# A change to a kernel

A Trainium2 kernel in Tile. Each change is traced through the code before it is run; then its result is given, and at the end why.

## The inputs

The reference program's inputs, by name, type and shape:

~~~text
x: float32 [8, 256, 256]
ctx_1024: float32 [8, 256, 256]
mask_BxS2_bk0: bool [8, 256]
g_xattn: float32 [2]
g_ffn: float32 [2]
L0_xattn_Wq: float32 [256, 256]
L0_xattn_bq: float32 [256]
L0_xattn_Wk: float32 [256, 256]
L0_xattn_bk: float32 [256]
L0_xattn_Wv: float32 [256, 256]
L0_xattn_bv: float32 [256]
L0_xattn_Wp: float32 [256, 256]
L0_xattn_bp: float32 [256]
L0_ffn_router_w: float32 [8, 256]
L0_ffn_router_b: float32 [8]
L0_ffn_W: float32 [8, 256, 512]
L0_ffn_V: float32 [8, 256, 512]
L0_ffn_W_out: float32 [8, 512, 256]
L1_xattn_W_Q: float32 [256, 256]
L1_xattn_b_Q: float32 [256]
L1_xattn_W_K: float32 [256, 256]
L1_xattn_b_K: float32 [256]
L1_xattn_W_V: float32 [256, 256]
L1_xattn_b_V: float32 [256]
L1_xattn_W_O: float32 [256, 256]
L1_xattn_b_O: float32 [256]
L1_ffn_gate_w: float32 [16, 256]
L1_ffn_Wg: float32 [16, 1024, 256]
L1_ffn_Wu: float32 [16, 1024, 256]
L1_ffn_Wd: float32 [16, 256, 1024]
L1_ffn_Sg: float32 [512, 256]
L1_ffn_Su: float32 [512, 256]
L1_ffn_Sd: float32 [256, 512]
~~~

## The kernel

This version passes the check below. Parts that the changes do not touch are left out, as marked.

~~~python
from contextlib import ExitStack, nullcontext
import numpy as np
import concourse.bacc as bacc
import concourse.bass as bass
import concourse.tile as tile
from concourse import mybir
from concourse._compat import with_exitstack
from concourse.bass_utils import run_bass_kernel_spmd
from concourse.masks import make_identity
F32 = mybir.dt.float32
BF16 = mybir.dt.bfloat16
I32 = mybir.dt.int32
# ... lines 13 to 16 left out
PSUM = bass.MemoryType.PSUM
DRAM = bass.MemoryType.DRAM
P = 128
B = 8
S = 256
D = 256
H = 16
HD = 16
N = B * S
NT = N // P
# ... lines 27 to 34 left out
class Net:
    def __init__(self, tc, consts):
# ... lines 37 to 41 left out
        self.ones = consts.tile([P, P], BF16, name="ones")
        nc.gpsimd.memset(self.ones, 1.0)
        self.before = consts.tile([P, P], BF16, name="before")
        nc.gpsimd.affine_select(
            out=self.before, in_=self.ones, pattern=[[1, P]], compare_op=ALU.is_gt, fill=0.0,
            base=0, channel_multiplier=-1,
        )
        self.x = consts.tile([P, NT, D], F32, name="x")
# ... lines 50 to 52 left out
        nc.vector.tensor_scalar(self.cols, count, -float(P), None, ALU.add)
        self.tile_no = consts.tile([P, NT], BF16, name="tile_no")
        nc.vector.tensor_copy(self.tile_no, count[:, 0:NT])
        row = self.x[:, 1, 0:NT].bitcast(I32)
        self.row_no = consts.tile([P, NT], BF16, name="row_no")
        nc.gpsimd.iota(row, pattern=[[0, NT]], base=0, channel_multiplier=1)
        nc.vector.tensor_copy(self.row_no, row)
    def copy(self, out, in_):
        self.flip ^= 1
        if self.flip:
# ... lines 63 to 76 stand in the diff
        u = pool.tile([P, n], F32, name=f"{name}_u", bufs=bufs)
        nc.vector.tensor_scalar(a, mv[:, :, 1], EPS, None, ALU.add)
# ... lines 79 to 87 stand in the diff
        for k, t in enumerate(pair):
            last = self.nc.vector.tensor_scalar(
                xn[:, k, :], self.x[:, t, :], mv[:, i + k, 0:1], r[:, i + k : i + k + 1],
                ALU.subtract, ALU.mult,
            )
        return last
    def turn(self, xn, psum, tag, out, copy):
        ps = psum.tile([P, 2, 2, P], F32, name="ln_ps", tag=tag)
        for k in range(2):
            for kc in range(2):
                self.nc.tensor.transpose(ps[:, kc, k, :], xn[:, k, kc * P : (kc + 1) * P], self.ident)
        copy(out, ps.rearrange("p k i q -> p k (i q)"))
    def norm_pair(self, stats, i, pair, xn, psum, tag, out, copy):
        last = self.normed(stats, i, pair, xn)
        self.turn(xn, psum, tag, out, copy)
        return last
    def attend(
        self, n, psum, find_maxima, place_maxima, weigh, values_of, normalise, extra, first=0
    ):
        with self.tc.manual_schedule(engines={mybir.EngineType.PE}):
            for s in range(n + 4):
# ... lines 109 to 120 stand in the diff
                    normalise((s - 5) // 2)
    def weighted(self, work, oT, widen, out):
        nc = self.nc
        den = work.tile([P, 16], F32, name="den")
        nc.vector.reciprocal(den, oT.rearrange("p a b d -> p (a b) d")[:, :, HD])
        o = work.tile([P, 8, 2, HD], F32, name="o_in")
        widen.tensor_tensor(
            o.rearrange("p b a d -> p a b d"), oT[:, :, :, 0:HD],
            den.rearrange("p (a b) -> p a b", a=2).unsqueeze(3).to_broadcast([P, 2, 8, HD]), ALU.mult,
        )
        nc.vector.transpose(out, o.rearrange("p b a d -> p (b a d)"))
    def unordered(self, put, group, puts):
        self.tc.declare_no_dep(put.ins, group=group, reason="other rows")
        self.tc.add_to_no_dep_group(group, put.ins)
        self.wait_for(put, puts)
    def wait_for(self, dma, puts):
        for name in puts:
            self.tc.add_manual_dep(
                dma.ins, name,
                mybir.DependencyInfo(mybir.DependencyClass.Sync, mybir.DependencyReason.DATA),
            )
    def prefix(self, psum, mask, n, tag="a", last=True):
        ps = psum.tile([P, NT, n], F32, name="prefix", tag=tag)
        self.nc.tensor.matmul(ps, self.before, mask, start=True, stop=False)
        for t in range(NT - 1):
            left = NT - 1 - t
            self.nc.tensor.matmul(
                ps[:, t + 1 :, :], self.ones, mask[:, t : t + 1, :].to_broadcast([P, left, n]),
                start=False, stop=last and t == NT - 2,
            )
        return ps
def attention0(net, ctxT, w, tanh_g, load_gates, router, kept, ps_s, kv1):
    tc, nc, x = net.tc, net.nc, net.x
    with ExitStack() as es:
        big = es.enter_context(tc.tile_pool(name="a0_big", bufs=1))
        qT = [kept[0], big.tile([P, S * HD], F32, name="qT")]
        kT = [kept[1], big.tile([P, S * HD], F32, name="kT")]
        v = [t.rearrange("p (k j d) -> p k j d", j=4, d=32) for t in kept[2:]]
        gb = big.tile([P, D], F32, name="gb")
# ... lines 160 to 163 left out
        pp = proj.enter_context(
            tc.tile_pool(name="a0_proj", bufs=1, side="right", reuse_waits="tile")
        )
        wq = pp.tile([P, 2, HD // 2, 32], F32, name="wq")
        wk = pp.tile([P, 2, HD // 2, 32], F32, name="wk")
        wv = pp.tile([P, 2, HD // 2, 32], F32, name="wv")
        bias = pp.tile([P, 34], F32, name="bias")
        xnT = pp.tile([P, 2, N], F32, name="xnT")
        def halves(ap):
            return ap.rearrange("p k (j b s) -> p k j b s", b=2, s=S)
        def load_ctx(bb, kc):
            nc.sync.dma_start(
                halves(ctxT)[:, kc, :, bb, :], halves(w["ctxT"])[:, kc, :, bb, :]
            )
        def load_x(bb):
            rows = lambda a: a.rearrange("p (j b t) d -> p j b t d", b=2, t=2)[:, :, bb, :, :]
            for j in range(4):
                nc.sync.dma_start(
                    rows(x)[:, j], rows(w["x"].rearrange("(t p) d -> p t d", p=P))[:, j]
                )
        nc.sync.dma_start(wv, w["wv0"])
        load_ctx(0, 0)
        load_ctx(0, 1)
# ... lines 187 to 197 stand in the diff
        nc.vector.tensor_copy(ident, net.ident)
        later = big.tile([P, P], BF16, name="later")
        causal = pp.tile([P, P], F32, name="causal")
        nc.gpsimd.memset(causal, 0.0)
        nc.gpsimd.affine_select(
            out=causal, in_=causal, pattern=[[-1, P]], compare_op=ALU.is_ge, fill=NEG,
            base=0, channel_multiplier=1,
        )
        nc.vector.tensor_copy(later, causal)
        def project(wt, src, bb, bias, put):
            for c in range(wt.shape[2]):
                ps = ps_s.tile([P, S], F32, name="proj", tag="s")
                for kc in range(2):
                    for j in range(4):
                        b = 2 * j + bb
                        nc.tensor.matmul(
                            ps[32 * j : 32 * j + 32, :], wt[:, kc, c, :],
                            src[:, kc, b * S : (b + 1) * S], start=kc == 0, stop=kc == 1,
                        )
                put(
                    c, ps, lambda out: nc.scalar.activation(
# ... lines 219 to 235 stand in the diff
            dst = kT[bb].rearrange("p (t c two) -> p t c two", c=HD // 2, two=2)
            lates = {}
            def put(c, ps, copy):
                nc.scalar.activation(
                    dst[:, :, c, 0], ps, AF.Identity, bias=bias[:, 16 + c : 17 + c],
                    scale=bias[:, 32:33],
                )
# ... lines 243 to 254 stand in the diff
                    kT[bb][HD + 1 + i : P : 32, :], w["parity"][i : i + 1, :].partition_broadcast(4)
                )
        def queries(bb):
# ... lines 258 to 264 stand in the diff
            for k0 in range(0, 32, 4):
                ps = ps_s.tile([P, 4, P], F32, name="vtr", tag="s")
                for k in range(4):
                    nc.tensor.transpose(
                        ps[:, k, :], vT[:, (k0 + k) * P : (k0 + k + 1) * P], net.ident
                    )
                net.copy(
# ... lines 272 to 293 stand in the diff
            return pairs
        def turn_norm(pairs):
            for t, xn in pairs:
                net.turn(xn, ps_s, "s", xnT[:, :, t * P : (t + 2) * P], net.copy)
        def find_maxima(u):
            bb, at = u // H, u % H * S
            m = maxima[u // 2 % 2]
            sc = [ps_s.tile([P, 3, P], F32, name="sc", tag="s") for _ in range(4)]
            for lo, n, q0 in ((0, 1, 0), (1, 2, P)):
                for j in range(4):
                    rows = slice(32 * j, 32 * j + 32)
                    nc.tensor.matmul(
                        sc[j][:, lo : lo + n, :], qT[bb][rows, at + q0 : at + q0 + P],
                        kT[bb][rows, at : at + n * P], start=lo == 0, stop=False,
                    )
            for j in range(4):
                nc.tensor.matmul(
                    sc[j][:, 0:3:2, :], ident, later.unsqueeze(1).to_broadcast([P, 2, P]),
                    start=False, stop=True,
                )
            for j in range(4):
                nc.vector.tensor_reduce(
                    m[:, :, 32 * j + HD + 1 + u % 2], sc[j], AX.X, ALU.max, negate=True
                )
        with tc.manual_schedule(engines={mybir.EngineType.PE}):
            ps = ps_s.tile([P, 4, P], F32, name="idle", tag="s")
# ... lines 320 to 337 stand in the diff
        one = es.enter_context(
            tc.tile_pool(name="a0_one", bufs=1, side="right", reuse_waits="tile")
        )
        work = es.enter_context(
            tc.tile_pool(name="a0_work", bufs=2, side="right", reuse_waits="tile")
        )
        wp = one.tile([P, HD // 2, D], F32, name="wp")
        nc.sync.dma_start(wp, w["wp0"])
        oT = [one.tile([P, S * HD // 2], F32, name="oT") for bb in range(2)]
        pTs, oAs = {}, {}
        def place_maxima(g, ps):
            m, bb, at = maxima[g % 2], g // 8, 2 * g % H * S
            both = m.rearrange("p b (j d) -> p b j d", d=32)[:, :, :, HD + 1 : HD + 3]
            nc.vector.tensor_tensor(both[:, 1, :, :], both[:, 1, :, :], both[:, 2, :, :], ALU.min)
            for qt in range(2):
                nc.tensor.transpose(ps[:, qt * P : (qt + 1) * P], m[:, qt, :], net.ident)
            q = qT[bb][:, at : at + 2 * S].rearrange("p (u q) -> p u q", u=2)
            both = ps.unsqueeze(1).to_broadcast([P, 2, S])
            nc.vector.tensor_tensor(q, q, both, ALU.add)
        def weigh(u):
            bb, at = u // H, u % H * S
            sc = [ps_s.tile([P, 3, P], F32, name="scT", tag="s") for _ in range(4)]
            for lo, n, k0 in ((0, 2, 0), (2, 1, P)):
                for j in range(4):
                    rows = slice(32 * j, 32 * j + 32)
                    nc.tensor.matmul(
                        sc[j][:, lo : lo + n, :], kT[bb][rows, at + k0 : at + k0 + P],
                        qT[bb][rows, at + k0 : at + S], start=True, stop=True,
                    )
            pTs[u] = []
            for j in range(4):
                p = work.tile([P, 3, P], F32, name="pT", bufs=9)
                nc.scalar.activation(p, sc[j], AF.Exp, scale=SCALE)
# ... lines 371 to 374 left out
                pTs[u].append(p)
        def values_of(u, o_ps):
            bb, h = u // H, u % H
            pT = pTs.pop(u)
            for kt, (lo, hi) in enumerate(((0, 2), (2, 3))):
                for j in range(4):
                    nc.tensor.matmul(
                        o_ps[32 * j : 32 * j + 32, kt * P :], v[bb][:, 2 * h + kt, j, :],
                        pT[j][:, lo:hi, :], start=kt == 0, stop=kt == 1,
                    )
            if u % 2 == 0:
                oAs[u // 2] = work.tile([P, 2, 2, P], F32, name="oA", tag="2k", bufs=5)
            nc.scalar.copy(
                oAs[u // 2][:, :, u % 2, :].rearrange("p i k -> p k i"),
                o_ps.rearrange("p (k i) -> p k i", i=2),
            )
        def normalise(g):
            bb, at = g // 8, 2 * g % H * S // 2
            oA = oAs.pop(g)
            turned = work.tile([P, 2, 8, 32], F32, name="o_turned", tag="2k", bufs=5)
# ... lines 395 to 397 left out
            net.weighted(work, turned, nc.vector, oT[bb][:, at : at + S])
        def project_out(k):
            bb, tt = divmod(k, 2)
            oT3 = oT[bb].rearrange("p (t c) -> p t c", c=HD // 2)
            ys = [ps_s.tile([P, D], F32, name="y", tag="s") for _ in range(4)]
            for c in range(HD // 2):
                for j in range(4):
                    rows = slice(32 * j, 32 * j + 32)
                    nc.tensor.matmul(
                        ys[j], oT3[rows, tt * P : (tt + 1) * P, c], wp[rows, c, :],
                        start=c == 0, stop=c == HD // 2 - 1,
                    )
            for j in range(4):
                t = 4 * j + k
                if k == 3 or j < 2:
                    nc.vector.scalar_tensor_tensor(
                        x[:, t, :], ys[j], tanh_g, x[:, t, :], ALU.mult, ALU.add
                    )
                else:
                    y = work.tile([P, D], F32, name="y_sb")
                    nc.scalar.activation(y, ys[j], AF.Identity, scale=tanh_g)
                    nc.gpsimd.tensor_tensor(x[:, t, :], x[:, t, :], y, ALU.add)
            router.keep_x(k)
# ... lines 421 to 441 stand in the diff
            2 * H, ps_s, find_maxima, place_maxima, weigh, values_of, normalise, extra, first=2
        )
        with tc.manual_schedule(engines={mybir.EngineType.PE}):
            kv1.fill("vv")
            router.choose(slice(0, 3))
            project_out(3)
            stats[3] = net.norm_stats(work, range(3, NT, 4), 2)
# ... lines 449 to 452 left out
            for args in waiting:
# ... lines 454 to 456 left out
class Router:
    def __init__(self, net, w, consts, dram, tanh_g):
        self.net, self.tanh_g, nc = net, tanh_g, net.nc
# ... lines 460 to 466 left out
        shape = [P, NT, E0]
        self.lg = consts.tile(shape, F32, name="lg")
        self.top = [consts.tile(shape, BF16, name=f"top{k}") for k in range(2)]
        self.sel = consts.tile(shape, BF16, name="sel")
        self.best = [consts.tile([P, NT], F32, name=f"best{k}") for k in range(2)]
        self.wgt = consts.tile(shape, F32, name="wgt")
        nc.gpsimd.memset(self.wgt, 0.0)
        self.key = consts.tile(shape, BF16, name="key")
        self.rest = consts.tile(shape, F32, name="rest")
        self.first = consts.tile([P, NT], BF16, name="first")
# ... lines 477 to 484 left out
        self.tok = consts.tile([P, NT, 2], BF16, name="tok")
        nc.vector.tensor_copy(self.tok[:, :, 0], net.tile_no)
        nc.vector.tensor_scalar(self.tok[:, :, 1], net.row_no, 1.0, None, ALU.add)
    def load(self):
        nc = self.net.nc
        for dst, src in self.loads:
            nc.sync.dma_start(dst, src)
# ... lines 492 to 499 left out
        self.puts = [put.ins.name]
    def keep_x(self, k):
        put = self.net.nc.sync.dma_start(self.sum_rows[:, k:NT:4, :], self.net.x[:, k:NT:4, :])
        self.puts.append(put.ins.name)
    def take_x(self):
        for b in range(B):
# ... lines 506 to 508 left out
    def norm(self, stats, i, pair, pool, psum, tag):
        xn = pool.tile([P, 2, D], F32, name="r_xn", tag="2k", bufs=5)
        xnT = pool.tile([P, 2, 2 * P], F32, name="r_xnT", tag="2k", bufs=5)
        self.net.norm_pair(stats, i, pair, xn, psum, tag, xnT, self.net.nc.scalar.copy)
        both = slice(pair[0], pair[1] + 1, pair[1] - pair[0])
        self.net.nc.sync.dma_start(self.rows[:, both, 0:D], xn)
        return both, xnT, psum, tag
    def logits(self, both, xnT, psum, tag):
        nc = self.net.nc
        ps = psum.tile([P, 2, E0], F32, name="lg_ps", tag=tag)
# ... lines 519 to 527 left out
    def choose(self, quarters):
# ... lines 529 to 533 left out
        shape = part(self.lg).shape
# ... lines 535 to 561 left out
    def place(self, one, work, kv1, psum):
        net, nc = self.net, self.net.nc
        self.work, self.found = work, None
        shape = [P, NT, E0]
        R0 = CAP0 // P
        with net.tc.manual_schedule(engines={mybir.EngineType.PE}):
# ... lines 568 to 573 left out
            slot = one.tile(shape, I32, name="slot")
# ... lines 575 to 599 left out
        net, work, nc = self.net, self.work, self.net.nc
# ... lines 601 to 607 left out
        ps = psum.tile([P, R0, 2], F32, name="idp", tag=tag)
# ... lines 609 to 615 left out
        self.found = nc.vector.scalar_tensor_tensor(
            ids, idf[:, :, 0], float(P), idf[:, :, 1], ALU.mult, ALU.add
        )
# ... lines 619 to 628 left out
    def add(self, e, ids, ys):
# ... lines 630 to 639 left out
class Kv1:
    def __init__(self, net, ctxT, w, kT, v, pool, psum, dram):
        self.net, self.ctxT, self.kT, self.v, self.psum, self.tag = net, ctxT, kT, v, psum, "s"
# ... lines 643 to 647 left out
        self.mask = pool.tile([P, 512], F32, name="mask32")
# ... lines 649 to 657 left out
        for dst, src in self.loads:
# ... lines 659 to 669 left out
        ps = self.psum.tile([P, 512], F32, name="kproj", tag=self.tag)
# ... lines 671 to 681 left out
    def values(self, t):
        nc = self.net.nc
        ps = self.psum.tile([P, D], F32, name="vproj", tag=self.tag)
        for kc in range(2):
            nc.tensor.matmul(
                ps, self.ctxT[:, kc, t * P : (t + 1) * P], self.wv[:, kc, :],
                start=kc == 0, stop=kc == 1,
            )
        nc.scalar.copy(
            self.v[t // 8][:, t % 8, :, 0:HD], ps.rearrange("p (h d) -> p h d", d=HD)
        )
def ffn0(net, w, router, work, nexts, kv1, meanwhile):
    tc, nc = net.tc, net.nc
    with ExitStack() as es:
        pool = lambda name: es.enter_context(
            tc.tile_pool(name=name, bufs=2, space=PSUM, reuse_waits="tile")
        )
        ps_a, ps_h, ps_y = pool("f0_ps_a"), pool("f0_ps_h"), pool("f0_ps_y")
        for e in range(E0):
# ... lines 701 to 728 left out
            for r in range(CAP0 // P):
# ... lines 730 to 735 left out
                y = work.tile([P, D], F32, name="y", bufs=4)
                weighed = nc.vector.tensor_scalar(
                    y, ps, rows[:, r, D + e : D + e + 1], router.tanh_g, ALU.mult, ALU.mult
                )
                ys.append(y)
            router.add(e, ids, ys)
            if e + 2 < E0:
                nexts.append(router.find_tokens(e + 2, ps_a, "a"))
            if e < 2:
                with tc.issue_after(weighed.ins):
                    meanwhile(ps_a, "a")
        kv1.psum, kv1.tag = ps_a, "a"
        with tc.issue_after(product.ins):
            kv1.fill("k" * 16 + "v" * NT)
def biases1(net, w, tanh_g, one, psum, tag):
# ... lines 751 to 753 left out
    gb = one.tile([P, D], F32, name="gb1")
    nc.sync.dma_start(bq, w["bq1"])
    nc.sync.dma_start(wo, w["wo1"])
    nc.sync.dma_start(gb, w["bo1"].partition_broadcast(P))
# ... lines 758 to 764 left out
    nc.sync.dma_start(mask8, w["mask"].rearrange("a b -> (a b)").partition_broadcast(P))
    nc.sync.dma_start(which, w["which"])
    some = one.tile([P, B], F32, name="some")
    scale = one.tile([P, 2, B], F32, name="q_scale")
    keep = one.tile([P, 2, B], F32, name="some_rows")
    bqs = one.tile([P, B, 2, 2], F32, name="bqs")
    nc.vector.tensor_reduce(some, mask8.rearrange("p (b k) -> p b k", b=B), AX.X, ALU.min)
    nc.vector.tensor_scalar(some, some, -1.0, 1.0, ALU.mult, ALU.add)
    bq2 = bq.rearrange("p (i two) -> p i two", two=2)
    for k in range(2):
        nc.vector.tensor_scalar(scale[:, k, :], some, which[:, k : k + 1], None, ALU.mult)
        nc.vector.tensor_scalar(keep[:, k, :], some, which[:, 2 + k : 3 + k], None, ALU.max)
        nc.vector.tensor_tensor(
            bqs[:, :, :, k], bq2[:, :, k].unsqueeze(1).to_broadcast([P, B, 2]),
            keep[:, k, :].unsqueeze(2).to_broadcast([P, B, 2]), ALU.mult,
        )
    ps = psum.tile([P, D], F32, name="gb_ps", tag=tag)
    for kc in range(2):
        nc.tensor.matmul(ps, wide[:, kc, :], wo[:, kc, :], start=kc == 0, stop=kc == 1)
    nc.vector.tensor_tensor(gb, gb, ps, ALU.add)
    nc.vector.tensor_scalar(gb, gb, tanh_g, None, ALU.mult)
    yield wo, gb, scale, bqs
def attention1(net, w, tanh_g, kT, v, biases, router, last, ps_s):
    tc, nc, x = net.tc, net.nc, net.x
    with ExitStack() as es:
        pool = lambda name, bufs, **kw: es.enter_context(
            tc.tile_pool(name=name, bufs=bufs, reuse_waits="tile", **kw)
        )
        one = pool("a1_one", 1)
        work = pool("a1_work", 2)
        wq = one.tile([P, 2, 2, P], F32, name="wq1")
        nc.sync.dma_start(wq, w["wq1"])
        wo, gb, scale, bqs = biases
        maxima = [one.tile([P, 2, P], F32, name=f"maxima{i}") for i in range(2)]
# ... lines 799 to 805 stand in the diff
            for i, b in enumerate(batches):
                stats[b] = found, 2 * i
        def normalise_x(b):
            t = 2 * b
            found, i = stats.pop(b)
            xnTs[b] = work.tile([P, 2, S], F32, name="xnT1")
            last = net.norm_pair(
                found, i, (t, t + 1), work.tile([P, 2, D], F32, name="xn1"), ps_s,
                "s", xnTs[b], nc.scalar.copy,
            )
            for k in range(2):
                nc.gpsimd.tensor_tensor(x[:, t + k, :], x[:, t + k, :], gb, ALU.add)
            return last
        def project(b, i):
            if i == 0:
                qTs[b] = work.tile([P, 4, S], F32, name="qT1")
            ps = ps_s.tile([P, S], F32, name="qproj", tag="s")
            for kc in range(2):
                nc.tensor.matmul(
                    ps, wq[:, kc, i, :], xnTs[b][:, kc, :], start=kc == 0, stop=kc == 1
                )
            late = work.tile([P, S], F32, name="q_late")
            for k, out in enumerate((qTs[b][:, 2 * i, :], late)):
                nc.scalar.activation(
                    out, ps, AF.Identity, bias=bqs[:, b, i, k : k + 1],
                    scale=scale[:, k, b : b + 1],
                )
            nc.vector.stream_shuffle(
                qTs[b][:, 2 * i + 1, :], late, list(range(16, 32)) + [0] + [1] * 15
            )
        def find_maxima(u):
            b, ch = divmod(u, 4)
            q, k = qTs[b], kT[ch // 2][:, ch % 2, b * S : (b + 1) * S]
            m = maxima[u // 2 % 2]
            sc = [ps_s.tile([P, 2, S], F32, name="sc1", tag="s") for _ in range(4)]
            for qt in range(2):
                for r in range(4):
                    rows = slice(32 * r, 32 * r + 32)
                    nc.tensor.matmul(
                        sc[r][:, qt, :], q[rows, ch, qt * P : (qt + 1) * P],
                        k[rows, :], start=True, stop=True,
                    )
            for r in range(4):
# ... lines 849 to 857 stand in the diff
                        project(0, 1)
                elif ch == 1:
                    normalise_x(b + 1)
                else:
                    project(b + 1, ch - 2)
        def place_maxima(g, ps):
            m = maxima[g % 2]
            for qt in range(2):
                nc.tensor.transpose(ps[:, qt * P : (qt + 1) * P], m[:, qt, :], net.ident)
            q = qTs[g // 2][:, 2 * g % 4 : 2 * g % 4 + 2, :]
            both = ps.unsqueeze(1).to_broadcast([P, 2, S])
            nc.vector.tensor_tensor(q, q, both, ALU.add)
        def weigh(u):
            b, ch = divmod(u, 4)
            q, k = qTs[b], kT[ch // 2][:, ch % 2, b * S : (b + 1) * S]
            sc = [ps_s.tile([P, 2, S], F32, name="scT1", tag="s") for _ in range(4)]
# ... lines 874 to 881 left out
            for r in range(4):
                p = work.tile([P, 2, S], F32, name="pT1", bufs=11)
                nc.scalar.activation(p, sc[r], AF.Exp, scale=SCALE)
                pTs[u].append(p)
        def values_of(u, o_ps):
            b, ch = u // 4, u % 4
            pT = pTs.pop(u)
            for kt in range(2):
                for r in range(4):
                    nc.tensor.matmul(
                        o_ps[32 * r : 32 * r + 32, :], v[b // 4][:, 2 * b % 8 + kt, 4 * ch + r, :],
                        pT[r][:, kt, :], start=kt == 0, stop=kt == 1,
                    )
            if u % 2 == 0:
                oAs[u // 2] = work.tile([P, 2, S], F32, name="oA1", bufs=2)
            nc.scalar.copy(oAs[u // 2][:, u % 2, :], o_ps)
        def normalise(g):
            b, i = divmod(g, 2)
            oA = oAs.pop(g)
# ... lines 901 to 904 left out
            oTs[b, i] = work.tile([P, S], F32, name="oT1", bufs=4)
            net.weighted(work, turned, nc.gpsimd, oTs[b, i])
        def project_out(b):
            y = ps_s.tile([P, 2, D], F32, name="y1", tag="s")
# ... lines 909 to 914 left out
            nc.vector.scalar_tensor_tensor(
                x[:, 2 * b : 2 * b + 2, :], y, tanh_g, x[:, 2 * b : 2 * b + 2, :],
                ALU.mult, ALU.add,
            )
        router.take_x()
        with tc.manual_schedule(engines={mybir.EngineType.PE}):
            find_stats((0,))
# ... lines 922 to 951 stand in the diff
            last.score((B - 2, B - 1), ps_s)
            last.fill(3)
class Last:
    def __init__(self, net, w, dram, one, few, xnT, tanh_g, out):
        self.net, self.w, self.one, self.few = net, w, one, few
        self.tanh_g, self.out = tanh_g, out
        nc = net.nc
# ... lines 959 to 967 left out
        self.scores = one.tile([P, NT, E1], F32, name="scores")
        self.table = dram.tile([N, ROW], F32, name="table")
        diff = few.tile([P, P], I32, name="diff", bufs=1)
        self.same = one.tile([P, P], BF16, name="same")
        nc.gpsimd.iota(diff, pattern=[[1, P]], base=P, channel_multiplier=-1)
        nc.vector.tensor_scalar(diff, diff, E1 - 1, None, ALU.bitwise_and)
        nc.vector.tensor_scalar(self.same, diff, 0.0, None, ALU.is_equal)
        self.ident = one.tile([P, P], BF16, name="ident1")
        nc.vector.tensor_copy(self.ident, net.ident)
# ... lines 977 to 985 stand in the diff
            self.st[0], 2 * (b - self.st[1]), (2 * b, 2 * b + 1), self.rows[b][:, :, 0:D], psum, "s",
            self.xnT[:, :, b * S : (b + 1) * S], self.net.nc.scalar.copy,
        )
        if self.shared is None:
            self.shared = self.share(psum)
    def score(self, batches, psum):
        nc, few = self.net.nc, self.few
        t0, n = 2 * batches[0], 2 * len(batches)
        shape = [P, n, E1]
        lg = psum.tile(shape, F32, name="lg1", tag="s")
        for i in range(n):
            t = t0 + i
            for kc in range(2):
                nc.tensor.matmul(
                    lg[:, i, :], self.xnT[:, kc, t * P : (t + 1) * P], self.wg[:, kc, :],
                    start=kc == 0, stop=kc == 1,
                )
        s = self.scores[:, t0 : t0 + n, :]
        top = few.tile([P, n], F32, name="top1")
        nc.vector.tensor_reduce(top, lg, AX.X, ALU.max)
        nc.vector.tensor_tensor(s, lg, top.unsqueeze(2).to_broadcast(shape), ALU.subtract)
        nc.scalar.activation(s, s, AF.Exp)
        nc.vector.tensor_reduce(top, s, AX.X, ALU.add)
        nc.vector.reciprocal(top, top)
        nc.vector.tensor_tensor(s, s, top.unsqueeze(2).to_broadcast(shape), ALU.mult)
        table = self.table.rearrange("(t p) c -> p t c", p=P)
        for i, b in enumerate(batches):
            rows = self.rows.pop(b)
            nc.gpsimd.tensor_copy(rows[:, :, D:ROW], s[:, 2 * i : 2 * i + 2, :])
            nc.sync.dma_start(table[:, 2 * b : 2 * b + 2, :], rows)
    def share(self, psum):
        nc, few, x = self.net.nc, self.few, self.net.x
        out = self.out.rearrange("(t p) d -> p t d", p=P)
        for blk in range(N // 512):
            hT = few.tile([P, FS // P, 512], F32, name="shT")
            for f in range(FS // P):
                g = psum.tile([P, 512], F32, name="sg_ps", tag="s")
                u = psum.tile([P, 512], F32, name="su_ps", tag="s")
                for dst, wt in ((g, self.sg), (u, self.su)):
                    for kc in range(2):
                        nc.tensor.matmul(
                            dst, wt[:, kc, f * P : (f + 1) * P],
# ... lines 1028 to 1030 left out
                        if kc == 1 and dst is u:
                            act = few.tile([P, 512], F32, name="sact")
# ... lines 1033 to 1035 left out
            for i in range(4):
                t = 4 * blk + i
                y = psum.tile([P, D], F32, name="sy", tag="s")
                for f in range(FS // P):
# ... lines 1040 to 1043 left out
                    if f == 3:
                        o = few.tile([P, D], F32, name="so", bufs=4)
                        nc.vector.scalar_tensor_tensor(
                            o, y, self.tanh_g, x[:, t, :], ALU.mult, ALU.add
                        )
                        put = nc.sync.dma_start(out[:, t, :], o)
                        self.puts.append(put.ins.name)
                    if f % 2:
                        yield
    def fill(self, n):
        for _ in range(n):
            next(self.shared, None)
    def choose(self, one, psum):
        self.list = one
        with self.net.tc.manual_schedule(engines={mybir.EngineType.PE}):
# ... lines 1059 to 1062 left out
            self.nexts.append(self.find_tokens(1, psum, "s"))
            self.fill(96)
    def find_places(self, one, psum):
        net, few, same = self.net, self.few, self.same
        nc = net.nc
        sT = one.tile([P, 2, P], F32, name="sT")
        ps = psum.tile([P, 2, P], F32, name="sT_ps", tag="s")
# ... lines 1070 to 1103 left out
        above = few.tile([P, 1], F32, name="above")
# ... lines 1105 to 1109 left out
        ps = psum.tile([P, 2, 2, P], F32, name="m_ps", tag="s")
# ... lines 1111 to 1114 left out
        ps = ps.rearrange("p k h (t e) -> p k (h t) e", e=E1)
# ... lines 1116 to 1119 left out
        ps = net.prefix(psum, sel.rearrange("p t k e -> p t (k e)"), 2 * E1, "s", last=False)
# ... lines 1121 to 1130 left out
        shape = [P, NT, E1]
        at = one.tile(shape, F32, name="at1")
# ... lines 1133 to 1147 left out
    def find_tokens(self, e, psum, tag):
        net, few = self.net, self.list
# ... lines 1150 to 1155 left out
        ps = psum.tile([P, 2, 2], F32, name="idp1", tag=tag)
# ... lines 1157 to 1173 left out
    def experts(self):
        net, w, out = self.net, self.w, self.out
        tc, nc = net.tc, net.nc
        with ExitStack() as es:
            pool = lambda name, **kw: es.enter_context(
                tc.tile_pool(name=name, bufs=2, reuse_waits="tile", **kw)
# ... lines 1180 to 1238 left out
def network(ctx, tc, w, out):
    nc = tc.nc
    consts = ctx.enter_context(tc.tile_pool(name="consts", bufs=1))
    dram = ctx.enter_context(tc.tile_pool(name="dram", bufs=1, space=DRAM))
    net = Net(tc, consts)
    tanh_g = consts.tile([P, 2, 2], F32, name="tanh_g")
# ... lines 1245 to 1249 left out
    values = ExitStack()
    with ExitStack() as right, ExitStack() as left:
        pool = lambda es, name, bufs=1, **kw: es.enter_context(
            tc.tile_pool(name=name, bufs=bufs, reuse_waits="tile", **kw)
# ... lines 1254 to 1260 left out
        with ExitStack() as psum:
            ps_s = pool(psum, "a0_ps_s", 8, space=PSUM)
# ... lines 1263 to 1273 left out
    one, few = pool(ctx, "f1_one", side="right"), pool(ctx, "f1_few", 2, side="right")
    last = Last(net, w, dram, one, few, k1[0], tanh_g[:, 1, 1:2], out)
    with ExitStack() as psum:
        ps_s = pool(psum, "a1_ps_s", 8, space=PSUM)
# ... lines 1278 to 1362 left out
~~~

## The check

Each version is built for the chip and then run in the instruction-level simulator with its race detector on. The run must end, and the outputs must be finite and agree with the reference within bounds. A version can fail by a data race, a semaphore race, a deadlock, NaN or inf, wrong values, a read of memory that it has not written, or a refusal by the build. The simulator fills memory that was never written with NaN and refuses most reads of bytes that still belong to an earlier tile. Tile gives a tile its slot at its first write; tiles of one tag take their slots in the order in which the code first writes them, while other ready work may be reordered; a deadlock over slots is found when the kernel is built. The race detector takes semaphore waits and drains, with what follows from them, as order. Queue order serves between TensorE's matmuls and transposes, except in the row-tile case below; on another engine it does not order a compute instruction's write after an earlier compute instruction's read, whatever the distance. It also counts as data races, when nothing orders them, two engines on one PSUM bank and 32-partition quadrant, reads included; two matmuls from different row tiles of one tiling mode into one bank and quadrant; and two Pool instructions in which different Q7 cores both read or both write the same 16 partitions, the cores being counted from each operand's start partition. A wait on an engine's compute instruction covers its earlier compute instructions. Most reads of SBUF or PSUM bytes last written under another tensor's name are refused, padding included.

## Change 1, to the kernel above

~~~diff
--- before.py
+++ after.py
@@ -63,14 +63,18 @@
             self.nc.scalar.copy(out, in_)
         else:
             self.nc.vector.tensor_copy(out, in_)
-    def norm_stats(self, pool, tiles, bufs, name="ln"):
-        nc, x = self.nc, self.x
-        n = len(tiles)
-        mv = pool.tile([P, n, 2], F32, name=f"{name}_mv", bufs=bufs)
-        for i, t in enumerate(tiles):
+    def norm_stats(self, pool, tiles, bufs, name="ln", steps=None):
+        mv = pool.tile([P, len(tiles), 2], F32, name=f"{name}_mv", bufs=bufs)
+        self.moments(pool, mv, 0, tiles)
+        return self.inverse(pool, mv, bufs, name, steps)
+    def moments(self, pool, mv, i, tiles):
+        for k, t in enumerate(tiles):
             st = pool.tile([P, 6], F32, name="ln_st", bufs=3)
-            nc.vector.bn_stats(st, x[:, t, :])
-            nc.vector.bn_aggr(mv[:, i, :], st)
+            self.nc.vector.bn_stats(st, self.x[:, t, :])
+            self.nc.vector.bn_aggr(mv[:, i + k, :], st)
+    def inverse(self, pool, mv, bufs, name="ln", steps=None):
+        nc = self.nc
+        n = mv.shape[1]
         a = pool.tile([P, n], F32, name=f"{name}_a", bufs=bufs)
         h = pool.tile([P, n], I32, name=f"{name}_h", bufs=bufs)
         r = pool.tile([P, n], F32, name=f"{name}_r", bufs=bufs)
@@ -79,9 +83,15 @@
         nc.vector.tensor_scalar(h, a.bitcast(I32), 1, None, ALU.logical_shift_right)
         nc.vector.tensor_scalar(r.bitcast(I32), h, -1.0, float(0x5F3759DF), ALU.mult, ALU.add)
         for _ in range(3):
-            nc.vector.scalar_tensor_tensor(u, r, -0.5, r, ALU.mult, ALU.mult)
-            nc.vector.tensor_tensor(u, u, a, ALU.mult)
-            nc.vector.scalar_tensor_tensor(r, u, 1.5, r, ALU.add, ALU.mult)
+            if steps is None:
+                nc.vector.scalar_tensor_tensor(u, r, -0.5, r, ALU.mult, ALU.mult)
+                nc.vector.tensor_tensor(u, u, a, ALU.mult)
+                nc.vector.scalar_tensor_tensor(r, u, 1.5, r, ALU.add, ALU.mult)
+            else:
+                steps.tensor_tensor(u, r, r, ALU.mult)
+                steps.tensor_tensor(u, u, a, ALU.mult)
+                steps.tensor_scalar(u, u, -0.5, 1.5, ALU.mult, ALU.add)
+                steps.tensor_tensor(r, r, u, ALU.mult)
         return mv, r
     def normed(self, stats, i, pair, xn):
         mv, r = stats
@@ -109,12 +119,10 @@
                 if first <= s < n:
                     find_maxima(s)
                 extra(s)
-                if s >= 2:
-                    ps = psum.tile([P, 2, S], F32, name="o_ps", tag="s")
                 if 0 <= s - 4 < n:
-                    values_of(s - 4, ps[:, 0, :])
+                    values_of(s - 4, psum.tile([P, S], F32, name="o_ps", tag="s"))
                 if s % 2 == 0 and 0 <= s - 2 < n:
-                    place_maxima(s // 2 - 1, ps[:, 1, :])
+                    place_maxima(s // 2 - 1, psum.tile([P, S], F32, name="mtr", tag="s"))
                 if 0 <= s - 3 < n:
                     weigh(s - 3)
                 if s % 2 == 1 and 0 <= s - 5 < n:
@@ -187,11 +195,11 @@
         nc.sync.dma_start(bias, w["b0"])
         nc.sync.dma_start(wk, w["wk0"])
         load_x(0)
+        load_ctx(1, 0)
+        load_ctx(1, 1)
         load_gates()
         nc.sync.dma_start(gb, w["bp0"].partition_broadcast(P))
         nc.sync.dma_start(wq, w["wq0"])
-        load_ctx(1, 0)
-        load_ctx(1, 1)
         load_x(1)
         router.load()
         ident = big.tile([P, P], BF16, name="ident16")
@@ -219,17 +227,19 @@
                         out, ps, AF.Identity, bias=bias[:, c : c + 1]
                     ),
                 )
-        shuffles = []
-        def shuffle(out, in_, mask):
-            shuffles.append(nc.vector.stream_shuffle(out, in_, mask).ins)
+        moves = []
+        def move(n=2):
+            for _ in range(n):
+                last = nc.vector.stream_shuffle(*moves.pop(0))
+            return last
         def project_pairs(wt, src, bb, bias, dst):
             dst = dst.rearrange("p (t c two) -> p t c two", c=HD // 2, two=2)
             def put(c, ps, copy):
                 copy(dst[:, :, c, 0])
                 if c % 4 == 3:
                     four = dst[:, :, c - 3 : c + 1, :]
-                    shuffle(
-                        four[:, :, :, 1], four[:, :, :, 0], [16 + i % 16 for i in range(32)]
+                    moves.append(
+                        (four[:, :, :, 1], four[:, :, :, 0], [16 + i % 16 for i in range(32)])
                     )
             project(wt, src, bb, bias, put)
         def keys(bb):
@@ -243,12 +253,20 @@
                 if c % 4 == 0:
                     lates[c // 4] = pp.tile([P, S, 4], F32, name="k_late", bufs=2)
                 late = lates[c // 4]
-                nc.vector.tensor_scalar(
-                    late[:, :, c % 4], ps, bias[:, 33:34], bias[:, 24 + c : 25 + c],
-                    ALU.mult, ALU.add,
-                )
+                if c < 4:
+                    nc.vector.tensor_scalar(
+                        late[:, :, c % 4], ps, bias[:, 33:34], bias[:, 24 + c : 25 + c],
+                        ALU.mult, ALU.add,
+                    )
+                else:
+                    nc.scalar.activation(
+                        late[:, :, c % 4], ps, AF.Identity, bias=bias[:, 24 + c : 25 + c],
+                        scale=bias[:, 33:34],
+                    )
                 if c % 4 == 3:
-                    shuffle(dst[:, :, c - 3 : c + 1, 1], late, list(range(16, 32)) + [0] * 16)
+                    moves.append(
+                        (dst[:, :, c - 3 : c + 1, 1], late, list(range(16, 32)) + [0] * 16)
+                    )
             project(wk, ctxT, bb, bias[:, 16:32], put)
             for i in range(2):
                 nc.sync.dma_start(
@@ -258,7 +276,7 @@
             project_pairs(wq, xnT, bb, bias[:, 8:16], qT[bb])
         vTs = {}
         def values(bb):
-            vTs[bb] = pp.tile([P, S * HD], F32, name="vT")
+            vTs[bb] = pp.tile([P, S * HD], F32, name="vT") if bb == 0 else pp.tile([P, S * HD], F32, name="vT")
             project_pairs(wv, ctxT, bb, bias[:, 0:8], vTs[bb])
         def turn_values(bb):
             vT = vTs[bb]
@@ -272,22 +290,29 @@
                     v[bb][:, k0 : k0 + 4, :, :].rearrange("p k j d -> p k (j d)"), ps
                 )
             nc.gpsimd.memset(v[bb][:, :, :, HD : HD + 1], 1.0)
-        def norm(bb):
+        def norm(bb, moved):
             tiles = [4 * j + 2 * bb + i for j in range(4) for i in range(2)]
-            with tc.issue_after(shuffles[-2 if bb == 0 else -1]):
-                mv, r = net.norm_stats(pp, tiles, 1)
+            with tc.issue_after(moved.ins):
+                mv, r = net.norm_stats(pp, tiles, 1, steps=nc.gpsimd)
                 less = pp.tile([P, 8], F32, name="less")
-                nc.vector.scalar_tensor_tensor(less, mv[:, :, 0], -1.0, r, ALU.mult, ALU.mult)
-                if bb == 0:
-                    nc.vector.tensor_scalar(gb, gb, tanh_g, None, ALU.mult)
+                nc.gpsimd.tensor_tensor(less, mv[:, :, 0], r, ALU.mult)
+                nc.gpsimd.tensor_scalar(less, less, -1.0, None, ALU.mult)
+            if bb == 0:
+                nc.gpsimd.tensor_scalar(gb, gb, tanh_g, None, ALU.mult)
             pairs = []
             for i in range(0, 8, 2):
                 xn = pp.tile([P, 2, D], F32, name="xn", bufs=4)
                 for k in range(2):
-                    nc.scalar.activation(
-                        xn[:, k, :], x[:, tiles[i + k], :], AF.Identity,
-                        bias=less[:, i + k : i + k + 1], scale=r[:, i + k : i + k + 1],
-                    )
+                    if i % 4 == 0:
+                        nc.scalar.activation(
+                            xn[:, k, :], x[:, tiles[i + k], :], AF.Identity,
+                            bias=less[:, i + k : i + k + 1], scale=r[:, i + k : i + k + 1],
+                        )
+                    else:
+                        nc.gpsimd.tensor_scalar(
+                            xn[:, k, :], x[:, tiles[i + k], :], mv[:, i + k, 0:1],
+                            r[:, i + k : i + k + 1], ALU.subtract, ALU.mult,
+                        )
                 pairs.append((tiles[i], xn))
             for t in tiles:
                 nc.gpsimd.tensor_tensor(x[:, t, :], x[:, t, :], gb, ALU.add)
@@ -320,18 +345,22 @@
             for k in range(24):
                 nc.tensor.transpose(ps[:, k % 4, :], net.ident, net.ident)
             values(0)
-            pairs = norm(0)
+            moved = move()
             keys(0)
+            pairs = norm(0, moved)
+            values(1)
             turn_values(0)
             turn_norm(pairs)
-            pairs = norm(1)
+            moved = move(4)
             queries(0)
-            values(1)
+            pairs = norm(1, moved)
+            move()
             keys(1)
             turn_values(1)
             turn_norm(pairs)
             find_maxima(0)
             find_maxima(1)
+            move()
             queries(1)
         kv1.load()
         proj.close()
@@ -421,21 +450,27 @@
         def norm_tiles(k, half):
             i, t = 2 * half, 8 * half + k
             waiting.append(router.norm(stats[k], i, (t, t + 4), work, ps_s, "s"))
-        waiting, stats = [], {}
+        waiting, stats, mvs = [], {}, {}
         def extra(s):
             if s % 8 == 5 and s > 8:
                 project_out(s // 8 - 1)
             k, i = divmod(s - 14, 8)
             if 0 <= k < 3:
                 if i == 0:
-                    stats[k] = net.norm_stats(work, range(k, NT, 4), 2)
-                elif i == 2:
+                    mvs[k] = work.tile([P, 4, 2], F32, name="r_mv")
+                if i < 2:
+                    net.moments(work, mvs[k], 2 * i, (k + 8 * i, k + 8 * i + 4))
+                if i == 1:
+                    stats[k] = net.inverse(work, mvs.pop(k), 2, steps=nc.gpsimd)
+                elif i == 3:
                     norm_tiles(k, 0)
-                elif i == 3:
+                elif i == 4:
                     router.logits(*waiting.pop())
                     norm_tiles(k, 1)
-                elif i == 4:
+                elif i == 5:
                     router.logits(*waiting.pop())
+            if s in (4, 6):
+                move(1)
             if s > 2 * H:
                 kv1.fill("v")
         net.attend(
@@ -799,7 +834,7 @@
         for m in maxima:
             nc.gpsimd.memset(m, 0.0)
         qTs, pTs, oAs, oTs = {}, {}, {}, {}
-        stats, xnTs = {}, {}
+        stats, mvs, xnTs = {}, {}, {}
         def find_stats(batches):
             tiles = range(2 * batches[0], 2 * batches[-1] + 2)
             found = net.norm_stats(work, tiles, 1, f"ln{batches[0]}")
@@ -849,9 +884,19 @@
                 found = nc.vector.tensor_reduce(
                     m[:, :, 32 * r + HD + 1 + u % 2], sc[r], AX.X, ALU.max, negate=True
                 )
-            if u == 5:
+            pair, i = divmod(u - 4, 8)
+            batches = range(2 * pair + 3, min(2 * pair + 5, B))
+            if batches and u > 3 and i < 3:
                 with tc.issue_after(found.ins):
-                    find_stats(range(4, B))
+                    if i == 0:
+                        mvs[pair] = work.tile([P, 2 * len(batches), 2], F32, name="x_mv")
+                    if i < len(batches):
+                        t = 2 * batches[i]
+                        net.moments(work, mvs[pair], 2 * i, (t, t + 1))
+                    if i == 2:
+                        found = net.inverse(work, mvs.pop(pair), 2, "x_ln", nc.gpsimd)
+                        for k, other in enumerate(batches):
+                            stats[other] = found, 2 * k
             if b + 1 < B:
                 if ch == 0:
                     if b == 0:
@@ -922,30 +967,26 @@
             first = normalise_x(0)
             project(0, 0)
             with tc.issue_after(first.ins):
-                find_stats((1, 2, 3))
+                find_stats((1, 2))
         def extra(s):
             b, i = divmod(s - 9, 4)
             if b >= 0:
                 if i == 0:
+                    if b > 0 and b % 2 == 0:
+                        last.score((b - 2, b - 1), ps_s)
                     project_out(b)
-                    if b == B - 2:
-                        last.stats((b,))
-                    elif b % 2:
-                        last.stats((b - 1, b))
-                elif i == 2 and b == B - 2:
+                    last.moments(b)
+                elif i == 2 and (b % 2 or b == B - 2):
+                    last.norm(b - b % 2, ps_s)
+                elif i == 3 and b % 2:
                     last.norm(b, ps_s)
-                elif i > 0 and b % 2:
-                    if i < 3:
-                        last.norm(b - 2 + i, ps_s)
-                    else:
-                        last.score((b - 1, b), ps_s)
             if s > 4 * B + 2:
                 last.fill(3)
         net.attend(4 * B, ps_s, find_maxima, place_maxima, weigh, values_of, normalise, extra)
         with tc.manual_schedule(engines={mybir.EngineType.PE}):
             last.fill(6)
             project_out(B - 1)
-            last.stats((B - 1,))
+            last.moments(B - 1)
             last.fill(6)
             last.norm(B - 1, ps_s)
             last.fill(2)
@@ -977,9 +1018,16 @@
         self.rows = {}
         self.shared = None
         self.puts = []
-    def stats(self, batches):
-        tiles = range(2 * batches[0], 2 * batches[-1] + 2)
-        self.st = self.net.norm_stats(self.few, tiles, 2), batches[0]
+    def moments(self, b):
+        net, few = self.net, self.few
+        alone = b >= B - 2
+        first = b if alone else b - b % 2
+        if b == first:
+            self.mv = few.tile([P, 2 if alone else 4, 2], F32, name="y_mv")
+        net.moments(few, self.mv, 2 * (b - first), (2 * b, 2 * b + 1))
+        if alone or b % 2:
+            steps = net.nc.gpsimd if b < B - 1 else None
+            self.st = net.inverse(few, self.mv, 2, steps=steps), first
     def norm(self, b, psum):
         self.rows[b] = self.few.tile([P, 2, ROW], F32, name="xn3")
         self.net.norm_pair(
~~~

### Trace

1. The diff, hunk by hunk.
 - `norm_stats` is split into `moments` (tiles `ln_st`) and `inverse`, which has an optional `steps` engine.
 - `attend`: one two-half PSUM tile becomes separate `o_ps` and `mtr` tiles, both tag "s".
 - `load_ctx(1, ·)` is issued before `load_gates()`.
 - `shuffle` becomes a list `moves`, popped by `move(n)`.
 - `keys`: late halves with c >= 4 go to ScalarE; shuffles are deferred.
 - `values`: the `vT` allocation becomes a conditional.
 - `norm(bb, moved)`: steps, `less`, `gb` and half of `xn` go to Pool.
 - Prologue order: `values(1)` now stands before `turn_values(0)`.
 - `extra` of attention0: moments over two trips, `move(1)` at s = 4 and 6.
 - attention1: statistics in pairs (`x_mv`, `x_ln`).
 - `Last`: `moments`, `norm` and `score` are rescheduled (`y_mv`).

2. `moments`/`inverse`. Old step: u = -0.5·r·r, then u·a, then (u+1.5)·r. New: r·r, ·a, then ·(-0.5)+1.5, then r·u. Same formula. `n = mv.shape[1]` is 8 for attention0 and 4 or 2 elsewhere. The Pool operands `u`, `r`, `a` are SBUF tiles over 128 partitions from partition 0, so each Q7 core stays on its own 16. `a` and `r` come from VectorE; tile dependencies give the cross-engine waits. The first write to every new byte precedes its read: `mv` is filled by `bn_aggr(mv[:, i + k, :], st)` before `mv[:, :, 1]`.

3. `attend`. s = 2: the old code made a tile, the new makes only `mtr` for `place_maxima(0, …)`. s = 4: `o_ps` for `values_of(0)`, then `mtr` for `place_maxima(1)`. s = 5: `o_ps` only. s = n+3 = 35 with n = 32: `values_of(31)`. Each is 256 fp32, 1 KiB, padded to a bank. Does the added slot request stall the ring of 8? `o_ps` is freed by `nc.scalar.copy`, `mtr` by `tensor_tensor(q, q, both, ALU.add)`; neither waits for a PE instruction later than its own tile. In `values_of` the flags are `start=kt == 0` on the full width. No fault here.

4. `moves`, by hand. `values(0)` appends at c = 3 and c = 7: two entries. `move()` pops both, before `turn_values(0)` transposes vT[0]. `keys(0)` appends 2, `values(1)` 2; `move(4)` pops those four in order. `queries(0)` appends 2, popped by the `move()` before `keys(1)`. `keys(1)` appends 2, popped after the two `find_maxima`. `queries(1)` appends 2, popped at s = 4 and s = 6. Are those two too late? qT[1] is first read at u = 16, so s = 16. Their operands are views of qT[1] in `big`, alive after `proj.close()`. `k_late` has 2 buffers: the two of `keys(0)` are released by `move(4)` before `keys(1)` writes the third. The counts close.

5. `values`. The line is `vTs[bb] = pp.tile([P, S * HD], F32, name="vT") if bb == 0 else pp.tile([P, S * HD], F32, name="vT")`. Both arms are the same, in `pp`, which has `bufs=1`. Do the two tiles share a slot? No tag and no bufs are given, so the tag follows the name; the code elsewhere relies on that, as with `name="k_late", bufs=2` and `name="xn", bufs=4`, allocated repeatedly. So vT[1] gets its slot only once vT[0] is released, that is, after all its readers.

6. Who are vT[0]'s readers? The projections' in-place shuffles, popped by the first `move()`, and `turn_values(0)`: `nc.tensor.transpose(ps[:, k, :], vT[:, …], net.ident)`, 8 tiles `vtr` of 4 transposes each. The order before the change was `values(0)`, `norm(0)`, `keys(0)`, `turn_values(0)`, `turn_norm`, `norm(1)`, `queries(0)`, `values(1)`: vT[0] was finished before vT[1] began. The new order is `values(0)`, `move()`, `keys(0)`, `norm(0, moved)`, `values(1)`, `turn_values(0)`. The first write of vT[1] now comes in program order before the last read of vT[0].

7. Can the TensorE run past `values(1)` to reach those transposes? The block is under `tc.manual_schedule(engines={mybir.EngineType.PE})`, so PE keeps the written order. `project` takes one tile `ps_s.tile([P, S], F32, name="proj", tag="s")` per c, with `wt.shape[2]` = HD//2 = 8: eight tiles in `values(1)`. The pool is `pool(psum, "a0_ps_s", 8, space=PSUM)`, eight slots.
 - c = 0: takes a slot freed by `keys(0)`; the matmuls run. Its drain is `nc.scalar.activation(out, ps, AF.Identity, …)` into vT[1], which waits for the slot of vT[0].
 - c = 3: same, its drain behind the same wait.
 - c = 7: the eighth slot; all eight now hold undrained `proj` tiles.
 - `turn_values(0)`, k0 = 0: `ps_s.tile([P, 4, P], F32, name="vtr", tag="s")` needs the slot of `values(1)` c = 0, freed only by its activation.

8. The cycle: `vtr` 0's transpose waits for the activation of c = 0; that activation waits for vT[0]'s release; the release waits for every transpose of `turn_values(0)`, `vtr` 0 included. Could something else free a slot? Tiles of one tag are first written in code order, and every earlier tile (`idle`, `values(0)`, `keys(0)`) has already given its slot up to one of the eight. Even with a spare PSUM slot, only one of the eight `vtr` tiles would gain it at first; here there is none. Reordering on ScalarE does not help, since the missing thing is PE progress. The cycle stands on any schedule and appears when slots are allocated at build.

9. Remaining places, briefly. `norm`: Pool's `xn` reads x before `x[:, t, :] += gb`, a tracked write after read; `mv[:, i + k, 0:1]` and `r` are [P, 1] SBUF scalars. `gb` is loaded by DMA before Pool scales it. `moved.ins` is a VectorE instruction, so it orders only the VectorE part of the block.

10. attention0's `extra`: s = 14 is k = 0, i = 0: `mvs[0]`, tiles 0 and 4 at index 0, 1. s = 15: index 2, 3 for tiles 8 and 12; `inverse`. s = 17 norms half 0 with tiles 0, 4; half 1 at s = 18 uses 8, 12. `project_out(0)` is at s = 13, before. The indices agree.

11. attention1: u = 4, 5, 6 make stats for batches 3 and 4; `normalise_x(3)` is at u = 9. u = 12 to 14 give 5 and 6, used at u = 17. u = 20 to 22 give batch 7, used at u = 25; pair 3 is an empty range. `find_stats((1, 2))` covers u = 1 and 5. `Last`: b = 1 completes `y_mv` for 0 and 1, norms at i = 2 and 3; b = 2 scores (0, 1); b = 6 is alone and normed at i = 2; b = 7 follows. Each `st` is read before it is replaced.

12. Weighing: steps 2 to 4 and 9 to 11 give no fault in the printed lines. Steps 5 to 8 give a closed wait between the one `vT` slot, the eight PSUM slots and the fixed PE order, independent of timing. The forecast is a deadlock over slots, found at the build before any simulated value exists.

Verdict before the run: it deadlocks (chance of passing: 3 in 100).

### Result

The version deadlocked.

~~~text
DeadlockException: Deadlock detected!
Tile vT_456 (needed by I-466, InstActivation from kernel.py::226) is waiting for a slot of tag 'vT' (without tag= or offset=, a tile's tag is its name) of pool 'a0_proj' (bufs=1); all of that tag's slots are held by vT_213.
Tile vtr_537 (needed by I-538, InstMatmult from kernel.py::286) is waiting for a slot of tag 's' of pool 'a0_ps_s' (bufs=8); all of that tag's slots are held by proj_457, proj_467, proj_477, proj_487, proj_497, proj_507, proj_517, proj_527.
If the tiles on a line above must be live at the same time, raise bufs= for their tag or give some of them another tag.
  line 1407, in kernel: with tile.TileContext(nc) as tc:
~~~

## Trying a fix

Steps 5 to 8 found this fault: `vT_456` is the tile of `values(1)`, `vT_213` that of `values(0)`. The eight `proj` tiles, 457 to 527, are undrained, and `vtr_537` is the first of `turn_values(0)`. The second arm of the conditional needs storage other than `vT`.

~~~diff
--- before.py
+++ after.py
@@ -277,5 +277,5 @@
         vTs = {}
         def values(bb):
-            vTs[bb] = pp.tile([P, S * HD], F32, name="vT") if bb == 0 else pp.tile([P, S * HD], F32, name="vT")
+            vTs[bb] = pp.tile([P, S * HD], F32, name="vT") if bb == 0 else qT[1]
             project_pairs(wv, ctxT, bb, bias[:, 0:8], vTs[bb])
         def turn_values(bb):
~~~

`qT[1]` has the same shape and is idle until `queries(1)`, which follows `turn_values(1)` and rewrites every column. The drains of `values(1)` then wait for no reader of `vT`, and no SBUF is added. The new write after read between the transposes and `queries(1)` points backwards in PE order and is tracked by Tile. What remains is a left-out early use of `qT[1]` or a second fault in the rescheduled statistics. Chance of passing: 88 in 100.

The patched version gave wrong values.

~~~text
output 0 (8, 256, 256): relative error 3.835e-01 (under 2e-2 is asked for); farthest at (5, 182, 209): 13.863729476928711 for -60.24095153808594
~~~

### A second try, on top of the first

The first fault is gone: the build passed and the run ended, so the wrong values come from a fault that the deadlock hid. The message gives only a relative error of 3.835e-01 and a worst place. `keys(bb)` writes rows `HD + 1 + i : P : 32` of `kT[bb]` from `w["parity"]` by DMA. Before the change its two shuffles preceded that DMA. The change's `moves.append` defers them to `move(4)` or the later `move()`. Each then writes all 32 rows of every group at `two` = 1, where rows 16 to 31 receive row 0 of `k_late`. The parity of every odd column is lost, so the placed maxima do not shift all keys of a query alike. The DMAs have to follow the pops; keeping the shuffles deferred preserves the change.

~~~diff
--- before.py
+++ after.py
@@ -269,4 +269,5 @@
                     )
             project(wk, ctxT, bb, bias[:, 16:32], put)
+        def mark(bb):
             for i in range(2):
                 nc.sync.dma_start(
@@ -353,4 +354,5 @@
             turn_norm(pairs)
             moved = move(4)
+            mark(0)
             queries(0)
             pairs = norm(1, moved)
@@ -362,4 +364,5 @@
             find_maxima(1)
             move()
+            mark(1)
             queries(1)
         kv1.load()
~~~

`mark(0)` follows the shuffles of `keys(0)` and precedes `find_maxima(0)`; `mark(1)` follows those of `keys(1)`, and `kT[1]` is first read at u = 16. Tile orders each DMA after the overlapping shuffle writes, so parity is whole in every column again. No tile or slot is added. The two DMA pairs now wait later on the sync queue, behind nothing that depends on them. A further value fault in left-out lines is the remaining risk. Chance of passing: 90 in 100.

The patched version passed the check.

The passing run, not made on a chip, confirms both cures together: storage for the second `vT`, and parity DMAs after the deferred shuffles. The first hunk alone gave wrong values; the second was not run alone. Given up is the parity DMAs' earlier issue. The first forecast put the second-fault risk in "the rescheduled statistics"; it lay in `keys`. That losing parity makes the shift uneven rests on `w["parity"]`, whose contents are not printed.

## Why change 1 failed

Two rules decide. A tile without a tag takes its name as tag, so with `bufs=1` a second tile waits for the last reader of the first, and a PE order fixed by `manual_schedule` cannot bring that reader forward. Before the change, `turn_values(0)` stood before `values(1)`, which protected these lines.

The second rule is that Tile takes overlapping writes in program order, so the later one in the code leaves its value. Deferring a shuffle moves it past the DMA that was meant to have the last word. Before the change the shuffles ran inside `project`, ahead of the DMAs in `keys`. The order was then tracked, but the wrong write came last: no race, only wrong values.

`qT[1]` has the same shape `[P, S * HD]`, lives in `a0_big`, and is overwritten by `queries(1)` only after `turn_values(1)`. `mark(bb)` stands after the pops and before the first `find_maxima` that reads `kT[bb]`. The cures leave the order of `values(1)` and `turn_values(0)`, and the deferral, as the change set them.

On a chip. The build stops while the instructions are being ordered, so no program exists and nothing reaches a chip.

The trace in hindsight. The forecast of a deadlock was right, and by the true cause. The trace missed a second fault: step 4 counts the entries of `moves` and closes with "The counts close", but does not ask what else writes the rows of `kT`; step 12's "no fault in the printed lines" for steps 2 to 4 is therefore false. Step 2 is also false where it says "`n = mv.shape[1]` is 8 for attention0 and 4 or 2 elsewhere": attention0's `extra` makes `r_mv` as `[P, 4, 2]`, so n is 4 there too; 8 belongs to its `norm`. Step 8's "Even with a spare PSUM slot" supports nothing: a ninth slot could be drained by `net.copy` and reused by the next `vtr` (not run). The patched version passed with the Pool work and the statistics schedules of steps 2 and 9 to 11 unchanged, so within the check these hold.

To carry over. When a change moves a producer ahead of the last reader of an earlier tile whose slot it needs, as with the same tag and `bufs=1`, count the PSUM tiles that producer fills before its blocked drain. If they take every slot that the earlier reader needs on an engine kept in written order, the wait closes on itself. When a change defers a write, look for every other write to, or read of, the same bytes that it now passes: a deadlock at build can hide the wrong values.
